# A change to a kernel

A Trainium2 kernel in Tile for eight cores. Each change is traced through the code before it is run; then its result is given, and at the end why.

## The inputs

From the reference program:

~~~python
kernel_name = 'mk_macaron_d1_jaxref_r4_876934'
~~~

The reference program's inputs, by name, type and shape, before any split over the cores:

~~~text
L0_attn_x: bfloat16 [2, 2048, 256]
L0_attn_W1_q: bfloat16 [512, 64]
L0_attn_W2_q: bfloat16 [512, 64]
L0_attn_W1_k: bfloat16 [256, 64]
L0_attn_W2_k: bfloat16 [256, 64]
L0_attn_W_v: bfloat16 [256, 256]
L0_attn_b_v: bfloat16 [256]
L0_attn_W_o: bfloat16 [256, 256]
L0_attn_b_o: bfloat16 [256]
L0_ffn_gate_w: bfloat16 [16, 256]
L0_ffn_gate_b: bfloat16 [16]
L0_ffn_We1: bfloat16 [16, 256, 128]
L0_ffn_be1: bfloat16 [16, 128]
L0_ffn_We2: bfloat16 [16, 128, 256]
L0_ffn_be2: bfloat16 [16, 256]
L0_ffn_We3: bfloat16 [16, 256, 128]
L0_ffn_be3: bfloat16 [16, 128]
L0_ffn_ws1: bfloat16 [256, 256]
L0_ffn_bs1: bfloat16 [256]
L0_ffn_ws2: bfloat16 [256, 256]
L0_ffn_bs2: bfloat16 [256]
L0_ffn_ws3: bfloat16 [256, 256]
L0_ffn_bs3: bfloat16 [256]
~~~

## The kernel

This version passes the check below. Parts that the changes do not touch are left out, as marked.

~~~python
import numpy as np
import ml_dtypes
import concourse.bass as bass
import concourse.tile as tile
# ... lines 5 to 10 stand in the diff
ET = mybir.EngineType
PAIRS = [(0, 1), (0, 2), (0, 3), (1, 2), (1, 3), (2, 3)]
JSIGN = [1, -1, 1, 1, -1, 1]
GROUPS8 = [list(range(8))]
C0, C1 = 272, 256
def input_shard_spec():
    return {"L0_attn_x": ("core_a", None, None)}
def head_of(g, cq):
    jp, ip = g // 2, g % 2
# ... lines 20 to 31 stand in the diff
            for i in range(4):
                for cc in range(6):
                    a, b = PAIRS[5 - cc if perm else cc]
                    roles = [(0, a), (1, b), (0, b), (1, a)]
                    if perm and JSIGN[cc] < 0:
# ... lines 37 to 48 stand in the diff
        f[:, i] = ((q >= 6 * i) & (q < 6 * i + 6)) * 6.0 ** -0.5
    f[:, 4:8] = 1.0
    f[:, 4] = 0.0
    f[:, 8] = q == 24
    f[:, 9] = 1e-5
    f[:, 10] = 0.5 * 17 * np.log(2.0)
    f[:, 11:15] = row[:, None] == 32 * np.arange(4)[None, :] + 16
    f[:, 16:144] = np.eye(128)
    return bf.astype(ml_dtypes.bfloat16), f
class K:
    def __init__(self, tc, ins, outs, ctx):
# ... lines 60 to 66 left out
        P = lambda name, bufs, **kw: ctx.enter_context(tc.tile_pool(name=name, bufs=bufs, **kw))
        self.cst = P("cst", 1)
        self.wk = P("wk", 2)
        self.exq = P("exq", 4)
        self.ps = P("ps", 2, space=bass.MemoryType.PSUM)
    def psA(self):
        return self.ps.tile([128, 2, 512], F32, name="A", tag="A", bufs=2)
    def psO(self):
        return self.ps.tile([128, 512], F32, name="O", tag="O", bufs=1)
    def psM(self, dt=F32):
        return self.ps.tile([128, 512 if dt == F32 else 1024], dt, name="M", tag="M", bufs=3)
    def load(self):
# ... lines 79 to 81 left out
        cb_d = nc.inline_tensor(bfn, name="cstb_dram")
        cf_d = nc.inline_tensor(fn, name="cstf_dram")
        self.xc = c.tile([128, 4, 256], BF, name="xc")
        self.xh = c.tile([128, 256], BF, name="xh")
        nc.vector.memset(self.xh[:], 0.0)
        x4 = x[0].rearrange("(T m r i) d -> T r m i d", m=4, r=4, i=32)
        ld = lambda eng, T: eng.dma_start(out=self.xc[:, T, :], in_=x4[T, bass.ds(r, 1)].rearrange("o m i d -> (o m) i d"))
        ld(nc.sync, 0)
        ld(nc.scalar, 1)
        nc.sync.dma_start(
            out=self.xh[1:16, :],
            in_=x[0, 127:127 + 15 * 128, :].rearrange("(m t) d -> m t d", t=128)[:, bass.ds(r * 32, 1), :].rearrange("m o d -> m (o d)"),
        )
        nc.scalar.dma_start(out=self.xh[0:1, :], in_=x[0][bass.ds((r * 32 + 127) % 128, 1), :])
# ... lines 96 to 112 stand in the diff
        nc.sync.dma_start(out=self.bst[0:16, :], in_=I["ffn_be1"][:, :])
# ... lines 114 to 120 stand in the diff
            for h in range(2):
                nc.gpsimd.dma_start(out=self.wnat[:, h, :, 64 * s:64 * s + 64],
                                    in_=I[f"attn_{nm}_q"][256 * h:256 * h + 256].rearrange("(p k) e -> p k e", k=2))
        self.wo = c.tile([128, 2, 256], BF, name="wo")
        nc.gpsimd.dma_start(out=self.wo[:], in_=I["attn_W_o"].rearrange("(k p) e -> p k e", k=2))
        self.ws1 = c.tile([128, 2, 256], BF, name="ws1")
        self.ws3 = c.tile([128, 2, 256], BF, name="ws3")
        self.ws2 = c.tile([128, 2, 256], BF, name="ws2")
        nc.sync.dma_start(out=self.ws1[:], in_=I["ffn_ws1"].rearrange("(p k) i -> p k i", k=2))
        nc.sync.dma_start(out=self.ws3[:], in_=I["ffn_ws3"].rearrange("(p k) i -> p k i", k=2))
        self.w1, self.w3, self.w2 = [], [], []
        for q in range(4):
            for nm, lst in (("1", self.w1), ("3", self.w3)):
                t = c.tile([128, 4, 2, 128], BF, name=f"w{nm}_{q}")
                nc.sync.dma_start(out=t[:], in_=I["ffn_We" + nm][4 * q:4 * q + 4].rearrange("e (p k) i -> p e k i", k=2))
                lst.append(t)
# ... lines 137 to 140 left out
            self.w2.append(t)
        self.be2a = c.tile([128, 256], BF, name="be2a")
        nc.vector.memset(self.be2a[:], 0.0)
        nc.sync.dma_start(out=self.be2a[0:16, :], in_=I["ffn_be2"][:, :])
        nc.sync.dma_start(out=self.be2a[16:17, :], in_=I["ffn_bs2"].rearrange("(o d) -> o d", o=1))
        self.wv = c.tile([128, 2, 256], BF, name="wv")
        nc.sync.dma_start(out=self.wv[:], in_=I["attn_W_v"].rearrange("(p k) e -> p k e", k=2))
        self.bv = c.tile([128, 2, 1], BF, name="bv")
        nc.sync.dma_start(out=self.bv[:], in_=I["attn_b_v"].rearrange("(k p o) -> p k o", k=2, o=1))
        self.bo = c.tile([128, 2], BF, name="bo")
        nc.sync.dma_start(out=self.bo[:], in_=I["attn_b_o"].rearrange("(p k) -> p k", k=2))
# ... lines 152 to 164 stand in the diff
            nc.gpsimd.memset(va[:], 0.0)
            nc.gpsimd.memset(va[:, :, :, 16:17], 1.0)
            self.va.append(va)
        nc.gpsimd.memset(self.cbt[1][:], 0.0)
        nc.gpsimd.memset(self.cbt[1][:, :, 16:17], 1.0)
    def prep_ffn(self):
        nc, c = self.nc, self.cst
        self.gT = c.tile([128, 2, 16], BF, name="gT")
        pt = self.psM(BF)
        for k in range(2):
            nc.tensor.transpose(pt[:, 16 * k:16 * k + 16], self.gnat[:, k::2], self.ident[0:16, 0:16])
        nc.vector.tensor_copy(self.gT[:].rearrange("p k e -> p (k e)"), pt[:, 0:32])
        pt = self.psM(BF)
        nc.tensor.transpose(pt[:, 0:36], self.bst[:, :], self.ident[0:36, 0:36])
        self.bias = c.tile([128, 36], F32, name="bias")
        nc.vector.tensor_copy(self.bias[:], pt[:, 0:36])
        self.mask = c.tile([128, 32], BF, name="mask")
        nc.vector.tensor_copy(self.mask[:], self.tri[:, bass.ds(self.r * 32, 32)])
        self.hm = c.tile([128, 1], F32, name="hm")
# ... lines 184 to 207 stand in the diff
                nc.tensor.matmul(pt[:, kc:kc + 1], lhsT=self.wo[:, hc, kc::2], rhs=self.bv[:, hc, :],
# ... lines 209 to 228 stand in the diff
        xt = c.tile([128, 5, 256], BF, name="l1x")
        for t in range(5):
            nc.vector.tensor_scalar(xt[:, t, :], src[t], rs[:, t:t + 1], nb[:, t:t + 1], ALU.mult, ALU.add)
        for dst, get in ((self.xn1, lambda t: xt[:, t, :]), (self.xT, lambda t: src[t])):
            for t in range(5):
                w = 16 if t == 0 else 128
                o = 0 if t == 0 else 128 * t - 112
                pt = self.psM(BF)
                for k in range(2):
# ... lines 238 to 268 stand in the diff
        if n % 128:
            starts = [0] + starts
        NT = len(starts)
        if bg:
            yield
        lg = self.psM()
        for ti, s in enumerate(starts):
            for k in range(2):
                nc.tensor.matmul(lg[:, 16 * ti:16 * ti + 16], lhsT=xn(k)[:, s:s + 128], rhs=self.gT[:, k, :],
                                 start=(ti == 0 and k == 0), stop=(k == 1), skip_group_check=True)
        T = lambda nm_, *sh: wk.tile([128, NT, *sh], F32, name=nm_, tag=f"{nm_}{NT}", bufs=1)
        V = nc.vector
        b16 = lambda ap: ap.unsqueeze(2).broadcast_to([128, NT, 16])
        lg3 = lg[:, 0:16 * NT].rearrange("p (t e) -> p t e", e=16)
        mx = T("g_mx")
        V.reduce_max(mx[:], lg3, axis=AX)
        ex = T("g_ex", 16)
        V.tensor_tensor(ex[:], lg3, b16(mx[:]), ALU.subtract)
        if bg:
            yield
            yield
        nc.scalar.activation(ex[:], ex[:], AF.Exp)
        sm = T("g_sm")
        V.reduce_sum(sm[:], ex[:], axis=AX)
        V.reciprocal(sm[:], sm[:])
        pr = T("g_pr", 16)
        V.tensor_tensor(pr[:], ex[:], b16(sm[:]), ALU.mult)
        sc = T("g_sc", 16)
        V.tensor_tensor(sc[:], pr[:], self.gb[:].unsqueeze(1).broadcast_to([128, NT, 16]), ALU.add)
# ... lines 298 to 300 left out
        V.tensor_tensor(m2, s2[:, :, :, 0], s2[:, :, :, 1], ALU.max)
        V.tensor_tensor(a2, s2[:, :, :, 0], s2[:, :, :, 1], ALU.add)
        t1 = T("g_t1", 4)[:].rearrange("p t g -> p (t g)")
        gs = T("g_gs", 4)[:].rearrange("p t g -> p (t g)")
        V.tensor_tensor(t1, m2[:, :, 0], m2[:, :, 1], ALU.add)
        V.tensor_tensor(gs, a2[:, :, 0], a2[:, :, 1], ALU.max)
        V.tensor_tensor(gs, gs, t1, ALU.max)
# ... lines 308 to 310 left out
        V.tensor_tensor(M[:], g2[:, :, :, 0], g2[:, :, :, 1], ALU.max)
        V.tensor_tensor(mm[:], g2[:, :, :, 0], g2[:, :, :, 1], ALU.min)
        th = T("g_th")
        th2 = T("g_th2")
        V.tensor_tensor(th[:], M[:, :, 0], M[:, :, 1], ALU.min)
        V.tensor_tensor(th2[:], mm[:, :, 0], mm[:, :, 1], ALU.max)
        V.tensor_tensor(th[:], th[:], th2[:], ALU.max)
        kp = T("g_kp", 4)
        V.tensor_tensor(kp[:], gs.rearrange("p (t g) -> p t g", g=4), th[:].unsqueeze(2).broadcast_to([128, NT, 4]), ALU.is_ge)
        V.tensor_scalar(kp[:], kp[:], -1.0, 1e30, ALU.add, ALU.mult)
        sc4 = sc[:].rearrange("p t (g f) -> p (t g) f", f=4)
        V.tensor_tensor(sc4, sc4, kp[:].rearrange("p t g -> p (t g)").unsqueeze(2).broadcast_to([128, NT * 4, 4]), ALU.add)
        t8 = T("g_t8", 8)
        for ti in range(NT):
            V.max(t8[:, ti, :], sc[:, ti, :])
        V.tensor_tensor(sc[:], sc[:], t8[:, :, 1:2].broadcast_to([128, NT, 16]), ALU.is_ge)
        V.tensor_tensor(cbt[:, 0:NT, 0:16], sc[:], pr[:], ALU.mult)
        if bg:
            for _ in range(4):
                yield
        cT = self.cst.tile([128, n], BF, name=f"cT{nm}")
        pt = self.psM(BF)
        for ti, s in enumerate(starts):
            nc.tensor.transpose(pt[:, 128 * ti:128 * ti + 128], cbt[:, ti, :], self.ident)
        h = n % 128
        if h:
            V.tensor_copy(cT[:, 0:h], pt[:, 0:h])
        V.tensor_copy(cT[:, h:n], pt[:, 128 * NT - (n - h):128 * NT])
        cdr = nc.dram_tensor(f"cdr{nm}", [16, n], BF)
        nc.sync.dma_start(out=cdr[:, :], in_=cT[0:16, :])
        parts = [(C0, 528)] if n == 528 else [(0, n)]
        self.cB = [None] if n == 528 else []
        for a, b in parts:
            cB = self.cst.tile([128, 16 * 272], BF, name=f"cB{nm}_{a}", tag="cB0" if nm == "g2" or (nm == "g1" and a == 0) else "cB1")
            cB = cB[:, 0:16 * (b - a)].rearrange("p (e t) -> p e t", e=16)
            nc.sync.dma_start(out=cB, in_=cdr[:, a:b].unsqueeze(0).broadcast_to([128, 16, b - a]))
            self.cB.append(cB)
        self.cT = cT
    def experts(self, e):
        if e < 16:
            q, f = e // 4, e % 4
            return (lambda k: self.w1[q][:, f, k, :], lambda k: self.w3[q][:, f, k, :], lambda k: self.w2[q][:, f, k::2],
                    self.bias[:, e:e + 1], self.bias[:, 16 + e:17 + e])
        s = e - 16
# ... lines 355 to 363 stand in the diff
        W2 = self.experts(e)[2]
        for k in range(2):
            self.nc.tensor.matmul(y[k], lhsT=W2(k), rhs=g, start=first and (k == 0 or not shared), stop=False, skip_group_check=True)
    def w2_end(self, y, cT):
        for k in range(2):
# ... lines 369 to 395 stand in the diff
                    nc.scalar.copy(cs, cp[:, 0:n])
                    nc.vector.tensor_tensor(w, w, cs, ALU.mult)
                else:
                    nc.vector.tensor_tensor(w, w, cB[:, e, :], ALU.mult)
            gs.append((e, w))
            if i >= LAG:
                self.w2_mm(y, shared, *gs[i - LAG][:1], gs[i - LAG][0] == 16, gs[i - LAG][1])
            yield
        for e, w in gs[18 - LAG:]:
            self.w2_mm(y, shared, e, e == 16, w)
        self.w2_end(y, cT)
        self.y = y
    def fb_h(self, xn, cB, wide):
# ... lines 409 to 414 left out
        for i, e in enumerate(self.ORDER):
            W1, W3, _, b1, b3 = self.experts(e)
            if wide:
                if i % 2 == 0:
                    t = self.psA()
                h = t[:, i % 2, :]
            else:
                h = self.psM()[:]
            for hi, W in ((0, W1), (1, W3)):
                for k in range(2):
                    nc.tensor.matmul(h[:, 256 * hi:256 * hi + n], lhsT=W(k), rhs=xn(k), start=(k == 0 and hi == 0),
                                     stop=(k == 1), skip_group_check=True)
            if wide:
                nc.scalar.activation(H1[:, i, :], h[:, 0:n], AF.Identity, bias=b1)
            else:
                nc.vector.tensor_scalar(H1[:, i, :], h[:, 0:n], b1, None, ALU.add)
            if e < 16:
                nc.vector.scalar_tensor_tensor(H3[:, i, :], h[:, 256:256 + n], b3, cB[:, e, :], ALU.add, ALU.mult)
            else:
                nc.vector.tensor_scalar(H3[:, i, :], h[:, 256:256 + n], b3, None, ALU.add)
            yield
    def fb_silu(self):
        nc = self.nc
        H1, H3 = self.H13
        self.tab(True)
        for a in range(0, 18, 9):
            nc.scalar.activation(H1[:, a:a + 9, :], H1[:, a:a + 9, :], AF.Silu)
        self.tab(False)
        for a in range(0, 18, 3):
# ... lines 444 to 450 stand in the diff
                yield
        self.w2_end(y, cT)
        self.y = y
    def resid(self, y, x, n, nm, bg=False):
        nc = self.nc
        x2 = self.cst.tile([128, 2, n], F32, name=nm)
# ... lines 457 to 468 stand in the diff
        for hi in range(2):
            p = self.psM()
            for half in range(2):
                a = 0
                for (Wt, xs) in srcs:
                    for k in range(2):
                        nc.tensor.matmul(p[:, 256 * half:256 * half + 256], lhsT=Wt[:, k, 2 * hi + half, :], rhs=xs(k),
# ... lines 476 to 520 stand in the diff
        if c == 0:
            self.halo = self.cst.tile([128, 2, 16], BF, name="halo")
            nc.vector.tensor_copy(self.halo[:], xn[:, :, 0:16])
# ... lines 524 to 536 stand in the diff
        kT = self.cst.tile([128, 8, 4, 32], BF, name=f"kT{c}")
        xa = self.cst.tile([128, 2, 8, 4, 32], BF, name=f"xa{c}", tag="xa")
        src = recv[:, bass.ds(self.b4, 4), :]
        nc.vector.tensor_scalar(kT[:], src[:, :, 0:256].rearrange("p r (m i) -> p m r i", i=32), self.e24, None, ALU.add)
        for k in range(2):
            nc.vector.tensor_copy(xa[:, k], src[:, :, 256 + 256 * k:512 + 256 * k].rearrange("p r (m i) -> p m r i", i=32))
        va = self.va[c]
        for mp in range(4):
            pv = self.psM()
            for mi in range(2):
                for k in range(2):
                    nc.tensor.matmul(pv[:, 256 * mi:256 * mi + 256], lhsT=xa[:, k, 2 * mp + mi].rearrange("p r i -> p (r i)"), rhs=self.wv[:, k, :],
                                     start=(k == 0 and mi == 0), stop=(k == 1), skip_group_check=True)
            nc.vector.tensor_copy(va[:, 2 * mp:2 * mp + 2, :, 0:16], pv[:].rearrange("p (m h d) -> p m h d", m=2, d=16))
        return kT
    def attn(self, c):
        nc, wk = self.nc, self.wk
        qp = self.qp[c]
# ... lines 555 to 558 left out
        steps = [(g, ms) for gp in range(2) for part in (packs[:d], packs[d:]) for g in (2 * gp, 2 * gp + 1) for ms in part]
        N = len(steps)
        Ss, Ps, Os = {}, {}, {}
        def widths(ms):
            o = 0
            for m in ms:
                q0 = max(0, 32 * (m - d))
                yield m, q0, 256 - q0, o
                o += 256 - q0
        def scores(i):
            g, ms = steps[i]
            jp, ip = g // 2, g % 2
            S = Ss[i] = self.psA()
            for m, q0, n, o in widths(ms):
                for jj in range(2):
                    j = 2 * jp + jj
                    nc.tensor.matmul(S[:, jj, 2 * o:2 * o + 2 * n].rearrange("p (a q) -> p a q", a=2),
                                     lhsT=self.kT[m // 8][32 * j:32 * j + 32, m % 8].rearrange("p r i -> p (r i)"),
                                     rhs=qp[32 * j:32 * j + 32, 2 * ip:2 * ip + 2, q0:256], start=True, stop=True)
        def expo(i):
            g, ms = steps[i]
            S = Ss.pop(i)
            w = 2 * sum(n for _, _, n, _ in widths(ms))
            P = Ps[i] = self.exq.tile([128, 2, 512], BF, name="P", tag="P")
            nc.scalar.activation(P[:, :, 0:w], S[:, :, 0:w], AF.Exp)
            for m, q0, n, o in widths(ms):
                if m >= d:
                    pv = P[:, :, 2 * o:2 * o + 2 * n].rearrange("p a (b q) -> p a b q", b=2)[:, :, :, 0:32]
                    nc.vector.tensor_tensor(pv, pv, self.mask[:].unsqueeze(1).unsqueeze(1).broadcast_to([128, 2, 2, 32]), ALU.min)
        def pv(i):
            g, ms = steps[i]
            P = Ps.pop(i)
            if ms is packs[0] and g % 2 == 0:
                Os[0] = self.psO()
            O = Os[0][:, 256 * (g % 2):256 * (g % 2) + 256]
            for m, q0, n, o in widths(ms):
                for cq in range(4):
                    nc.tensor.matmul(O[32 * cq:32 * cq + 32, q0:256], lhsT=self.va[m // 8][:, m % 8, head_of(g, cq), :],
                                     rhs=P[:, cq // 2, 2 * o + n * (cq % 2):2 * o + n * (cq % 2) + n],
                                     start=(m == 0 and g % 2 == 0), stop=(ms is packs[-1] and m == ms[-1]),
                                     tile_position=(0, 32 * cq), skip_group_check=True)
            if ms is packs[-1]:
                Ob = wk.tile([128, 256], F32, name="Ob", tag="Ob")
                nc.vector.tensor_copy(Ob[:], O)
                todo.append(lambda: den(g, Ob))
        def den(g, Ob):
            db = self.psM()
            for t in range(2):
                nc.tensor.matmul(db[:, 256 + 4 * t:260 + 4 * t], lhsT=Ob[:, 128 * t:128 * t + 128], rhs=self.dsel,
                                 start=(t == 0), stop=True, skip_group_check=True)
            rd = wk.tile([128, 8], F32, name="rd", tag="rd")
            nc.vector.reciprocal(rd[:], db[:, 256:264])
            rb = wk.tile([128, 256], F32, name="rb", tag="rb", bufs=1)
            nc.vector.tensor_copy(rb[:].rearrange("p (t d) -> p t d", d=32), rd[:].unsqueeze(2).broadcast_to([128, 8, 32]))
            todo.append(lambda: norm(g, Ob, db, rb))
        def norm(g, Ob, db, rb):
            for t in range(2):
                nc.tensor.matmul(db[:, 128 * t:128 * t + 128], lhsT=rb[:, 128 * t:128 * t + 128],
                                 rhs=self.identf, start=False, stop=True, skip_group_check=True)
            nc.vector.tensor_tensor(at[:, g, :], Ob[:], db[:, 0:256], ALU.mult)
# ... lines 619 to 621 left out
        for i in range(N):
# ... lines 623 to 629 left out
            yield
        pv(N - 1)
        while todo:
            todo.pop(0)()
    def out_proj(self, c, at, x2):
        nc = self.nc
        h = 16 if c == 0 else 0
        x3 = self.cst.tile([128, 2, 256], F32, name=f"x3_{c}")
        for k in range(2):
            po = self.psM()
            for g in range(4):
                nc.tensor.matmul(po[:, 0:256], lhsT=self.wop[:, g, k::2], rhs=at[:, g, :], start=(g == 0), stop=(g == 3))
            nc.vector.scalar_tensor_tensor(x3[:, k, :], po[:, 0:256], self.bot[:, k:k + 1], x2[:, k, h:h + 256], ALU.add, ALU.add)
        xb = self.wk.tile([128, 2 * 272], BF, name="r_b", tag="r_b")[:, 0:512].rearrange("p (k t) -> p k t", k=2)
        nc.vector.tensor_copy(xb, x3[:])
        return x3, xb
    def finish(self, c, y, x3):
        nc, tc = self.nc, self.tc
        x4 = self.wk.tile([128, 2, 256], BF, name="x4", tag="x4", bufs=1)
        for k in range(2):
            nc.vector.scalar_tensor_tensor(x4[:, k, :], y[k], 0.5, x3[:, k, :], ALU.mult, ALU.add)
        yield
        ob = self.cst.tile([128, 2, 128, 2], BF, name=f"ob{c}")
        pt = self.psM(BF)
        for t in range(2):
            for k in range(2):
                nc.tensor.transpose(pt[:, 256 * t + 128 * k:256 * t + 128 * k + 128], x4[:, k, 128 * t:128 * t + 128], self.ident)
        for t in range(2):
            nc.vector.tensor_copy(ob[:, t].rearrange("p d k -> p k d"), pt[:, 256 * t:256 * t + 256].rearrange("p (k d) -> p k d", k=2))
        ev = self.cst.tile([128, 6144], BF, name=f"ev{c}", tag="r0" if c else "r1")[:, 0:4096].rearrange("p (s f) -> p s f", s=8)
        obf = ob[:].rearrange("p t d k -> p (t d k)")
        with tc.collective(replica_groups=GROUPS8, shared_outs=[ev], sems=1) as cc:
            (s,) = cc.sems
            cc.remote_dma_broadcast_einops(ev, obf, remote_sem=s, repeat="R p f -> S p R f")
            cc.wait_inc(s, 16, acquire=[ev])
        o6 = self.out.rearrange("b (t m r i) d -> t b m i r d", t=4, m=4, r=4, i=32)
        for b in range(2):
            for t in range(2):
# ... lines 668 to 686 stand in the diff
        for _ in range(5):
            yield
        yield from self.fb_h(lambda k: xn[:, k, :], cB, False)
        yield
        yield
        self.fb_silu()
        yield
        yield
        yield
        yield from self.fb_w2(cT[:])
        yield
        yield from self.finish(0, self.y, x3)
    @staticmethod
    def drain(gen):
        for _ in gen:
            pass
    def run(self):
        nc, tc = self.nc, self.tc
        self.qp, self.kT, self.x2 = {}, {}, {}
        with tc.manual_schedule(engines={ET.Activation, ET.PE}):
            self.load()
            self.body()
# ... lines 709 to 742 stand in the diff
        self.drain(self.ffn_direct(lambda k: xn[:, k, :], 256, self.cT[:], self.cB[0], late=True))
        self.drain(self.finish(1, self.y, x3))
def kernel(tc, ins, outs):
    import contextlib
    with contextlib.ExitStack() as ctx:
        K(tc, ins, outs, ctx).run()
~~~

## The check

Each version is built for the chip and then run in the instruction-level simulator with its race detector on. The run must end, and the outputs must be finite and agree with the reference within bounds. A version can fail by a data race, a semaphore race, a deadlock, NaN or inf, wrong values, a read of memory that it has not written, or a refusal by the build. The simulator fills memory that was never written with NaN and refuses most reads of bytes that still belong to an earlier tile. Tile gives a tile its slot at its first write; tiles of one tag take their slots in the order in which the code first writes them, while other ready work may be reordered; a deadlock over slots is found when the kernel is built.

## Change 1, to the kernel above

~~~diff
--- before.py
+++ after.py
@@ -5,6 +5,7 @@
 from concourse import mybir
 BF = mybir.dt.bfloat16
 F32 = mybir.dt.float32
+I32 = mybir.dt.int32
 AF = mybir.ActivationFunctionType
 ALU = mybir.AluOpType
 AX = mybir.AxisListType.X
@@ -20,12 +21,13 @@
     jj, ii = cq // 2, cq % 2
     return 4 * (2 * jp + jj) + 2 * ip + ii
 def const_tables():
-    bf = np.zeros((128, 128 * 3 + 1024 + 256), np.float32)
+    bf = np.zeros((128, 400 + 1024 + 256), np.float32)
     bf[:, 0:128] = np.eye(128)
     row = np.arange(128)
     grp = np.where(row % 32 < 24, (row // 32) * 4 + (row % 32) // 6, -1 - row)
-    bf[:, 128:256] = (grp[:, None] == grp[None, :]) * (grp[:, None] >= 0)
-    bf[:, 256:384] = np.where(row[None, :] >= row[:, None], 3.0e38, 0.0)
+    bf[:, 128:144] = grp[:, None] == np.arange(16)[None, :]
+    bf[:, 144:272] = 1.0 / 256.0
+    bf[:, 272:400] = np.where(row[None, :] >= row[:, None], 3.0e38, 0.0)
     for wk, perm in ((0, False), (1, True)):
         sel = np.zeros((128, 4, 128), np.float32)
         for j in range(4):
@@ -37,12 +39,12 @@
                         roles = roles[2:] + roles[:2]
                     for ty, (s, f) in enumerate(roles):
                         sel[64 * s + 16 * j + 4 * i + f, ty, 32 * j + 6 * i + cc] = 1.0
-        bf[:, 384 + 512 * wk:896 + 512 * wk] = sel.reshape(128, 512)
+        bf[:, 400 + 512 * wk:912 + 512 * wk] = sel.reshape(128, 512)
     for ip in range(2):
         for cq in range(4):
             for d in range(16):
                 src = 16 * (4 * (cq // 2) + 2 * ip + cq % 2) + d
-                bf[src, 1408 + 128 * ip + 32 * cq + d] = 1.0
+                bf[src, 1424 + 128 * ip + 32 * cq + d] = 1.0
     f = np.zeros((128, 144), np.float32)
     q = row % 32
     for i in range(4):
@@ -96,17 +98,17 @@
         ld(nc.sync, 2)
         ld(nc.scalar, 3)
         self.tab(False)
-        cb = c.tile([128, 1664], BF, name="cstb")
+        cb = c.tile([128, 1680], BF, name="cstb")
         cf = c.tile([128, 144], F32, name="cstf")
-        nc.gpsimd.dma_start(out=cb[:, 0:384], in_=cb_d[:, 0:384])
+        nc.gpsimd.dma_start(out=cb[:, 0:400], in_=cb_d[:, 0:400])
         nc.gpsimd.dma_start(out=cf[:], in_=cf_d[:, :])
         self.gnat = c.tile([16, 256], BF, name="gnat")
         nc.scalar.dma_start(out=self.gnat[:], in_=I["ffn_gate_w"][:, :])
         self.gb = c.tile([128, 16], BF, name="gb")
         nc.scalar.dma_start(out=self.gb[:], in_=I["ffn_gate_b"].rearrange("(o e) -> o e", o=1).broadcast_to([128, 16]))
-        self.ident, self.G, self.tri = cb[:, 0:128], cb[:, 128:256], cb[:, 256:384]
-        self.selq, self.selk = cb[:, 384:896], cb[:, 896:1408]
-        self.selo = [cb[:, 1408:1536], cb[:, 1536:1664]]
+        self.ident, self.GH, self.ones, self.tri = cb[:, 0:128], cb[:, 128:144], cb[:, 144:272], cb[:, 272:400]
+        self.selq, self.selk = cb[:, 400:912], cb[:, 912:1424]
+        self.selo = [cb[:, 1424:1552], cb[:, 1552:1680]]
         self.im, self.hm4, self.e24 = cf[:, 0:4], cf[:, 4:8], cf[:, 8:9]
         self.eps, self.lnsc, self.dsel, self.identf = cf[:, 9:10], cf[:, 10:11], cf[:, 11:15], cf[:, 16:144]
         self.bst = c.tile([36, 128], BF, name="bst")
@@ -114,7 +116,7 @@
         nc.sync.dma_start(out=self.bst[16:32, :], in_=I["ffn_be3"][:, :])
         nc.gpsimd.dma_start(out=self.bst[32:34, :], in_=I["ffn_bs1"].rearrange("(s i) -> s i", s=2))
         nc.gpsimd.dma_start(out=self.bst[34:36, :], in_=I["ffn_bs3"].rearrange("(s i) -> s i", s=2))
-        nc.gpsimd.dma_start(out=cb[:, 384:1664], in_=cb_d[:, 384:1664])
+        nc.gpsimd.dma_start(out=cb[:, 400:1680], in_=cb_d[:, 400:1680])
         self.wnat = c.tile([128, 3, 2, 128], BF, name="wnat")
         for s, nm in ((0, "W1"), (1, "W2")):
             nc.gpsimd.dma_start(out=self.wnat[:, 2, :, 64 * s:64 * s + 64], in_=I[f"attn_{nm}_k"].rearrange("(p k) e -> p k e", k=2))
@@ -152,13 +154,13 @@
         self.cbt = [c.tile([128, 5, 128], BF, name=f"cbt{w}") for w in range(2)]
         self.warm = c.tile([128, 512], BF, name="warm")
         nc.vector.memset(self.warm[:], 0.0)
-        self.ones = c.tile([128, 128], BF, name="ones")
-        nc.vector.memset(self.ones[:], 1.0 / 256.0)
         nc.vector.memset(self.cbt[0][:], 0.0)
         nc.vector.memset(self.cbt[0][:, :, 16:17], 1.0)
-        for i in range(16):
-            wp = self.psA()
-            nc.tensor.matmul(wp[:, 0, 0:512], lhsT=self.ones[:], rhs=self.warm[:], start=True, stop=True)
+        self.rbk = [c.tile([128, 2, 128], F32, name=f"rbk{w}") for w in range(2)]
+        for w in range(2):
+            nc.vector.memset(self.rbk[w][:], 0.0)
+        for i in range(12):
+            self.dummy(self.psA()[:, 0, :])
         self.va = []
         for ch in range(2):
             va = c.tile([128, 8, 16, 32], BF, name=f"va{ch}")
@@ -184,24 +186,29 @@
         nc.vector.tensor_copy(self.hm[:], self.hm4[:, bass.ds(self.r, 1)])
     def prep_attn(self):
         nc, c = self.nc, self.cst
-        self.W = []
-        for w in range(3):
+        self.W = {}
+        for w in (2, 0, 1):
             Wt = c.tile([128, 2, 4, 128], BF, name=f"Wext{w}")
             pt = self.psM(BF)
             for k in range(2):
                 nc.tensor.transpose(pt[:, 128 * k:128 * k + 128], self.wnat[:, w, k, :], self.ident)
             nt = self.wk.tile([128, 256], BF, name="natT", tag="natT")
-            nc.scalar.copy(nt[:], pt[:, 0:256])
+            nc.vector.tensor_copy(nt[:], pt[:, 0:256])
+            yield
             for k in range(2):
                 pm = self.psM()
                 nc.tensor.matmul(pm[:], lhsT=nt[:, 128 * k:128 * k + 128], rhs=self.selk if w == 2 else self.selq, start=True, stop=True)
-                nc.scalar.copy(Wt[:, k].rearrange("p a b -> p (a b)"), pm[:])
-            self.W.append(Wt)
+                (nc.scalar.copy if k else nc.vector.tensor_copy)(Wt[:, k].rearrange("p a b -> p (a b)"), pm[:])
+                yield
+            self.W[w] = Wt
         self.wop = c.tile([128, 4, 256], BF, name="wop")
-        for g in range(4):
+        for gp in range(2):
             pm = self.psM()
-            nc.tensor.matmul(pm[:, 0:256], lhsT=self.selo[g % 2], rhs=self.wo[:, g // 2, :], start=True, stop=True)
-            nc.scalar.copy(self.wop[:, g, :], pm[:, 0:256])
+            for ip in range(2):
+                nc.tensor.matmul(pm[:, 256 * ip:256 * ip + 256], lhsT=self.selo[ip], rhs=self.wo[:, gp, :],
+                                 start=(ip == 0), stop=True, skip_group_check=True)
+            nc.scalar.copy(self.wop[:, 2 * gp:2 * gp + 2, :], pm[:].rearrange("p (a b) -> p a b", a=2))
+            yield
         pt = self.psM()
         for kc in range(2):
             for hc in range(2):
@@ -209,20 +216,34 @@
                                  start=(hc == 0), stop=(hc == 1))
         self.bot = c.tile([128, 2], F32, name="bot")
         nc.vector.tensor_tensor(self.bot[:], pt[:, 0:2], self.bo[:], ALU.add)
+    def dummy(self, dst):
+        self.nc.tensor.matmul(dst, lhsT=self.warm[:, 0:128], rhs=self.warm[:], start=True, stop=True, skip_group_check=True)
+    def rsqrt(self, x, w):
+        V = self.nc.vector
+        y = self.wk.tile([128, w], F32, name="rs_y", tag=f"rs_y{w}")
+        t = self.wk.tile([128, w], F32, name="rs_t", tag=f"rs_t{w}")
+        V.tensor_scalar(y[:].bitcast(I32), x[:].bitcast(I32), 1, None, ALU.logical_shift_right)
+        V.tensor_scalar(y[:].bitcast(I32), y[:].bitcast(I32), -1, 0x5F3759DF, ALU.mult, ALU.add)
+        for _ in range(2):
+            V.tensor_tensor(t[:], y[:], y[:], ALU.mult)
+            V.tensor_tensor(t[:], t[:], x[:], ALU.mult)
+            V.tensor_scalar(t[:], t[:], -0.5, 1.5, ALU.mult, ALU.add)
+            V.tensor_tensor(y[:], y[:], t[:], ALU.mult)
+        return y
     def tab(self, silu):
-        self.nc.scalar.preload_act_table_set("silu_and_others" if silu else "natural_log_exp_and_others")
+        self.nc.scalar.preload_act_table_set("silu_and_others" if silu else "exp_and_others")
     def ln1(self):
         nc, wk, c = self.nc, self.wk, self.cst
         st = c.tile([128, 5, 6], F32, name="l1st")
         mv = c.tile([128, 5, 2], F32, name="l1mv")
-        rs = c.tile([128, 5], F32, name="l1rs")
         nb = c.tile([128, 5], F32, name="l1nb")
         src = [self.xh[:]] + [self.xc[:, t, :] for t in range(4)]
         for t in range(5):
             nc.vector.bn_stats(st[:, t, :], src[t])
             nc.vector.bn_aggr(mv[:, t, :], st[:, t, :])
-        nc.scalar.activation(rs[:], mv[:, :, 1], AF.Ln, bias=self.eps)
-        nc.scalar.activation(rs[:], rs[:], AF.Exp, scale=-0.5)
+        xe = c.tile([128, 5], F32, name="l1xe")
+        nc.vector.tensor_scalar(xe[:], mv[:, :, 1], 1e-5, None, ALU.add)
+        rs = self.rsqrt(xe, 5)
         nc.vector.scalar_tensor_tensor(nb[:], mv[:, :, 0], -1.0, rs[:], ALU.mult, ALU.mult)
         self.xT = c.tile([128, 2, 528], BF, name="xT")
         self.xn1 = c.tile([128, 2, 528], BF, name="xn1")
@@ -238,31 +259,46 @@
                     nc.tensor.transpose(pt[:, w * k:w * k + w], get(t)[0:w, k::2], self.ident[0:w, 0:w])
                 eng = nc.vector.tensor_copy if dst is self.xn1 else nc.scalar.copy
                 eng(dst[:, :, o:o + w], pt[:, 0:2 * w].rearrange("p (k t) -> p k t", k=2))
-    def ln_T(self, xb, xsrc, n, name, bg=False):
+    def ln_T(self, xb, xsrc, n, name, act=False):
         nc = self.nc
         mean = self.psM()
         for k in range(2):
-            nc.tensor.matmul(mean[:, 0:n], lhsT=self.ones[:], rhs=xb[:, k, :], start=(k == 0), stop=(k == 1))
-        yield
+            nc.tensor.matmul(mean[:, 0:n], lhsT=self.ones, rhs=xb[:, k, :], start=(k == 0), stop=(k == 1))
         d = self.wk.tile([128, 2 * 272], F32, name="ln_d", tag="ln_d")[:, 0:2 * n].rearrange("p (k t) -> p k t", k=2)
         nc.vector.tensor_tensor(d, xsrc, mean[:, 0:n].unsqueeze(1).broadcast_to([128, 2, n]), ALU.subtract)
+        yield
         sq = self.wk.tile([128, 2 * 272], BF, name="ln_sq", tag="ln_sq")[:, 0:2 * n].rearrange("p (k t) -> p k t", k=2)
-        if bg:
+        if act:
+            nc.scalar.activation(sq, d, AF.Square)
+        else:
             nc.vector.tensor_tensor(sq, d, d, ALU.mult)
-            yield
-        else:
-            nc.scalar.activation(sq, d, AF.Square)
+        yield
+        h = n % 128
+        tl = ([(0, h)] if h else []) + [(s, 128) for s in range(h, n, 128)]
+        NT = len(tl)
         var = self.psM()
-        for k in range(2):
-            nc.tensor.matmul(var[:, 0:n], lhsT=self.ones[:], rhs=sq[:, k, :], start=(k == 0), stop=(k == 1))
-        for _ in range(3 if bg else 1):
-            yield
-        rs = self.wk.tile([128, 272], F32, name="ln_rs", tag="ln_rs")[:, 0:n]
-        nc.scalar.activation(rs, var[:, 0:n], AF.Ln, bias=self.eps)
-        nc.scalar.activation(rs, rs, AF.Exp, scale=-0.5)
+        for ti, (s, w) in enumerate(tl):
+            for k in range(2):
+                nc.tensor.matmul(var[0:w, ti:ti + 1], lhsT=sq[:, k, s:s + w], rhs=self.ones[:, 0:1],
+                                 start=(ti == 0 and k == 0), stop=(k == 1), skip_group_check=True)
+        xe = self.wk.tile([128, NT], F32, name="ln_xe", tag=f"ln_xe{NT}")
+        if h:
+            nc.vector.memset(xe[:, 0:1], 1.0)
+            nc.vector.tensor_scalar(xe[0:h, 0:1], var[0:h, 0:1], 1e-5, None, ALU.add)
+        nc.vector.tensor_scalar(xe[:, NT - 2:NT], var[:, NT - 2:NT], 1e-5, None, ALU.add)
+        rs = self.rsqrt(xe, NT)
+        rb = self.wk.tile([128, NT, 128], F32, name="ln_rb", tag=f"ln_rb{NT}", bufs=1)
+        nc.gpsimd.tensor_copy(rb[:], rs[:].unsqueeze(2).broadcast_to([128, NT, 128]))
+        yield
+        yield
+        yield
+        rsb = self.psM()
+        for ti, (s, w) in enumerate(tl):
+            nc.tensor.matmul(rsb[:, s:s + w], lhsT=rb[0:w, ti, :], rhs=self.identf[0:w, 0:w], start=(ti == 0), stop=True, skip_group_check=True)
         xn = self.cst.tile([128, 2, n], BF, name=name)
-        nc.vector.tensor_tensor(xn[:], d, rs.unsqueeze(1).broadcast_to([128, 2, n]), ALU.mult)
+        nc.vector.tensor_tensor(xn[:], d, rsb[:, 0:n].unsqueeze(1).broadcast_to([128, 2, n]), ALU.mult)
         self.xn = xn
+        yield
     def gate(self, xn, n, cbt, nm, bg=False):
         nc, wk = self.nc, self.wk
         starts = list(range(n % 128, n, 128))
@@ -355,9 +391,9 @@
         return (lambda k: self.ws1[:, k, 128 * s:128 * s + 128], lambda k: self.ws3[:, k, 128 * s:128 * s + 128],
                 lambda k: self.ws2[:, s, k::2], self.bias[:, 32 + s:33 + s], self.bias[:, 34 + s:35 + s])
     ORDER = [16, 17] + list(range(16))
-    def y_tiles(self, n):
+    def y_tiles(self, n, y_in_O):
         if n <= 256:
-            t = self.psM()
+            t = self.psO() if y_in_O else self.psM()
             return [t[:, 0:n], t[:, 256:256 + n]], True
         return [self.psO()[:, 0:n], self.psM()[:, 0:n]], False
     def w2_mm(self, y, shared, e, first, g):
@@ -369,27 +405,32 @@
             self.nc.tensor.matmul(y[k], lhsT=self.be2a[:, k::2], rhs=cT, start=False, stop=True, skip_group_check=True)
     def ffn_direct(self, xn, n, cT, cB, late=False):
         nc, wk = self.nc, self.wk
-        y, shared = self.y_tiles(n)
+        y, shared = self.y_tiles(n, True)
+        tA = [self.psA(), self.psA()]
+        bank = lambda j: tA[(j % 4) // 2][:, j % 2, :]
         if late:
             WB = self.cst.tile([128, 6144], BF, name="f_wb", tag="r1")
         gs = []
         LAG = 10 if late else 3
         for i, e in enumerate(self.ORDER):
             W1, W3, _, b1, b3 = self.experts(e)
-            h = self.psA()
+            if n <= 256:
+                h = [bank(i)[:, 0:n], bank(i)[:, 256:256 + n]]
+            else:
+                h = [bank(2 * i)[:, 0:n], bank(2 * i + 1)[:, 0:n]]
             for hi, W in ((0, W1), (1, W3)):
                 for k in range(2):
-                    nc.tensor.matmul(h[:, hi, 0:n], lhsT=W(k), rhs=xn(k), start=(k == 0), stop=(k == 1))
+                    nc.tensor.matmul(h[hi], lhsT=W(k), rhs=xn(k), start=(k == 0 and (hi == 0 or n > 256)), stop=(k == 1), skip_group_check=True)
             if e < 16 and cB is None:
                 cp = self.psM()
                 nc.tensor.matmul(cp[:, 0:n], lhsT=self.ident[:, e:e + 1].broadcast_to([128, 128]), rhs=cT, start=True, stop=True)
             s1 = wk.tile([128, 272], BF, name="f_s", tag="f_s", bufs=3)[:, 0:n]
-            nc.scalar.activation(s1, h[:, 0, 0:n], AF.Silu, bias=b1)
+            nc.scalar.activation(s1, h[0], AF.Silu, bias=b1)
             if not late:
                 w = wk.tile([128, 272], BF, name="f_w", tag="f_w", bufs=6)[:, 0:n]
             else:
                 w = WB[:, 256 * i:256 * i + 256]
-            nc.vector.scalar_tensor_tensor(w, h[:, 1, 0:n], b3, s1, ALU.add, ALU.mult)
+            nc.vector.scalar_tensor_tensor(w, h[1], b3, s1, ALU.add, ALU.mult)
             if e < 16:
                 if cB is None:
                     cs = wk.tile([128, 272], BF, name="f_c", tag="f_c", bufs=3)[:, 0:n]
@@ -444,7 +485,7 @@
             (nc.gpsimd if a % 2 else nc.vector).tensor_tensor(H3[:, a:a + 3, :], H1[:, a:a + 3, :], H3[:, a:a + 3, :], ALU.mult)
     def fb_w2(self, cT):
         H3 = self.H13[1]
-        y, shared = self.y_tiles(256)
+        y, shared = self.y_tiles(256, False)
         for i, e in enumerate(self.ORDER):
             self.w2_mm(y, shared, e, e == 16, H3[:, i, :])
             if i % 3 == 2:
@@ -457,12 +498,9 @@
         xb = self.wk.tile([128, 2 * 272], BF, name="r_b", tag="r_b")[:, 0:2 * n].rearrange("p (k t) -> p k t", k=2)
         for k in range(2):
             nc.vector.scalar_tensor_tensor(x2[:, k, :], y[k], 0.5, x[:, k, :], ALU.mult, ALU.add)
-            if bg:
-                nc.gpsimd.tensor_copy(xb[:, k, :], x2[:, k, :])
-            else:
-                nc.scalar.copy(xb[:, k, :], x2[:, k, :])
+            nc.gpsimd.tensor_copy(xb[:, k, :], x2[:, k, :])
         return x2, xb
-    def ext_norm(self, srcs, out, bg=False):
+    def ext_norm(self, srcs, out, which, act=False):
         nc, wk = self.nc, self.wk
         nt = len(srcs) * 2
         pr = []
@@ -476,45 +514,53 @@
                                          start=(a == 0 and half == 0), stop=(a == nt - 1), skip_group_check=True)
                         a += 1
             a = wk.tile([128, 256], F32, name="e_a", tag="e_a", bufs=2)
-            if not bg:
-                yield
-            (nc.vector.tensor_copy if bg else nc.scalar.copy)(a[:], p[:, 0:256])
-            m = wk.tile([128, 256], F32, name="e_m", tag="e_m", bufs=4)
+            (nc.scalar.copy if act else nc.vector.tensor_copy)(a[:], p[:, 0:256])
+            m = wk.tile([128, 256], F32, name="e_m", tag="e_m", bufs=2)
             nc.vector.tensor_tensor(m[:], a[:], p[:, 256:512], ALU.mult)
             pr.append(m)
-        L = wk.tile([128, 256], F32, name="e_L", tag="e_L", bufs=2)
+            yield
+        L = wk.tile([128, 256], F32, name="e_L", tag="e_L", bufs=1)
         nc.vector.tensor_tensor(L[:], pr[0][:], pr[1][:], ALU.subtract)
         sq = wk.tile([128, 256], BF, name="e_sq", tag="e_sq", bufs=2)
-        if bg:
-            nc.vector.tensor_tensor(sq[:], L[:], L[:], ALU.mult)
+        if act:
+            nc.scalar.activation(sq[:], L[:], AF.Square)
         else:
-            yield
-            nc.scalar.activation(sq[:], L[:], AF.Square)
+            nc.gpsimd.tensor_tensor(sq[:], L[:], L[:], ALU.mult)
+        yield
         yield
         n2 = self.psM()
-        nc.tensor.matmul(n2[:, 0:256], lhsT=self.G, rhs=sq[:], start=True, stop=True)
-        rn = wk.tile([128, 256], F32, name="e_rn", tag="e_rn", bufs=2)
-        nc.vector.tensor_scalar(rn[:], n2[:, 0:256], 1e-24, 2.0 ** 17, ALU.max, ALU.mult)
-        for _ in range(5 if bg else 1):
-            yield
-        nc.scalar.activation(rn[:], rn[:], AF.Ln)
-        nc.scalar.activation(rn[:], rn[:], AF.Exp, scale=-0.5, bias=self.lnsc)
-        nc.vector.tensor_tensor(out, L[:], rn[:], ALU.mult)
-    def qkv_send(self, c, xn, bg=False):
+        for t in range(2):
+            nc.tensor.matmul(n2[:, 16 * t:16 * t + 16], lhsT=sq[:, 128 * t:128 * t + 128], rhs=self.GH,
+                             start=(t == 0), stop=True, skip_group_check=True)
+        xe = wk.tile([128, 32], F32, name="e_xe", tag="e_xe")
+        nc.vector.tensor_scalar(xe[:], n2[:, 0:32], 1e-24, None, ALU.max)
+        rn = self.rsqrt(xe, 32)
+        rb = self.rbk[which]
+        nc.gpsimd.tensor_copy(rb[:].rearrange("p t (j q) -> p (t j) q", q=32)[:, :, 0:24].rearrange("p a (i c) -> p a i c", c=6),
+                              rn[:].rearrange("p (a i) -> p a i", i=4).unsqueeze(3).broadcast_to([128, 8, 4, 6]))
+        yield
+        yield
+        yield
+        rsb = self.psM()
+        for t in range(2):
+            nc.tensor.matmul(rsb[:, 128 * t:128 * t + 128], lhsT=rb[:, t, :], rhs=self.identf, start=(t == 0), stop=True, skip_group_check=True)
+        nc.vector.tensor_tensor(out, L[:], rsb[:, 0:256], ALU.mult)
+        yield
+    def qkv_send(self, c, xn, act):
         nc, tc, wk = self.nc, self.tc, self.wk
         h = 16 if c == 0 else 0
         pay = self.cst.tile([128, 768], BF, name=f"pay{c}")
         xo = xn[:, :, h:h + 256]
         nc.gpsimd.tensor_copy(pay[:, 256:768].rearrange("p (k t) -> p k t", k=2), xo)
         xs = lambda k: xn[:, k, h:h + 256]
-        yield from self.ext_norm([(self.W[2], xs)], pay[:, 0:256], bg)
+        yield from self.ext_norm([(self.W[2], xs)], pay[:, 0:256], 0, act)
         recv = self.cst.tile([128, 6144], BF, name=f"recv{c}", tag=f"r{c}")[:].rearrange("p (s f) -> p s f", s=8)
         with tc.collective(replica_groups=GROUPS8, shared_outs=[recv], sems=1) as cc:
             (s,) = cc.sems
             cc.remote_dma_broadcast_einops(recv, pay[:], remote_sem=s, repeat="R p f -> S p R f")
             cc.wait_inc(s, 16, acquire=[recv])
         self.recv = recv
-    def q_ext(self, c, xn, bg=False):
+    def q_ext(self, c, xn, act):
         nc, wk = self.nc, self.wk
         h = 16 if c == 0 else 0
         xs = lambda k: xn[:, k, h:h + 256]
@@ -524,13 +570,13 @@
             nc.vector.tensor_scalar(self.halo[:, :, 0:1], self.halo[:, :, 0:1], self.hm[:], None, ALU.mult)
         xp = wk.tile([128, 2, 8, 32], BF, name="xp", tag="xp")
         for k in range(2):
-            nc.vector.tensor_copy(xp[:, k, :, 1:32], xs(k).rearrange("p (m i) -> p m i", i=32)[:, :, 0:31])
-        nc.vector.tensor_copy(xp[:, :, :, 0], self.halo[:, :, 8 * c:8 * c + 8])
+            nc.gpsimd.tensor_copy(xp[:, k, :, 1:32], xs(k).rearrange("p (m i) -> p m i", i=32)[:, :, 0:31])
+        nc.gpsimd.tensor_copy(xp[:, :, :, 0], self.halo[:, :, 8 * c:8 * c + 8])
         lq = wk.tile([128, 256], F32, name="lq", tag="lq")
-        yield from self.ext_norm([(self.W[0], xs), (self.W[1], lambda k: xp[:, k].rearrange("p m i -> p (m i)"))], lq[:], bg)
+        yield from self.ext_norm([(self.W[0], xs), (self.W[1], lambda k: xp[:, k].rearrange("p m i -> p (m i)"))], lq[:], 1, act)
         qp = self.cst.tile([128, 4, 256], BF, name=f"qp{c}")
         for i in range(4):
-            (nc.gpsimd if bg else nc.vector).tensor_scalar(qp[:, i, :], lq[:], self.im[:, i:i + 1], None, ALU.mult)
+            nc.gpsimd.tensor_scalar(qp[:, i, :], lq[:], self.im[:, i:i + 1], None, ALU.mult)
         self.qp[c] = qp
     def kv_recv(self, c, recv):
         nc = self.nc
@@ -668,19 +714,23 @@
                 for m in range(4):
                     eng = nc.sync if (c == 0 or m % 2 == 0) else nc.scalar
                     eng.dma_start(out=o6[2 * c + t, b, m], in_=ev[32 * m:32 * m + 32, 4 * b:4 * b + 4, 256 * t:256 * t + 256])
-    def chain(self, c, xb, x2, n, recv):
-        yield from self.ln_T(xb, x2[:], n, f"xn2_{c}")
+    def chain(self, c, recv, act):
+        a, b = ((0, C0), (C0, 528))[c]
+        x2, xb = self.resid(self.y, self.xT[:, :, a:b], b - a, f"x2_{c}")
+        self.x2[c] = x2
+        yield
+        yield
+        yield from self.ln_T(xb, x2[:], b - a, f"xn2_{c}", act)
         xn = self.xn
-        yield from self.qkv_send(c, xn)
+        yield from self.qkv_send(c, xn, act)
         recv[c] = self.recv
-        yield from self.q_ext(c, xn)
+        yield from self.q_ext(c, xn, act)
     def bg_second(self):
         yield
         x3, xb = self.out_proj(0, self.at0, self.x2[0])
         yield
-        yield from self.ln_T(xb, x3[:], 256, "xn3_0", bg=True)
+        yield from self.ln_T(xb, x3[:], 256, "xn3_0")
         xn = self.xn
-        yield
         yield from self.gate(lambda k: xn[:, k, :], 256, self.cbt[1], "g2", bg=True)
         cT, cB = self.cT, self.cB[0]
         yield
@@ -709,34 +759,37 @@
     def body(self):
         self.prep_ffn()
         self.ln1()
-        self.prep_attn()
         self.drain(self.gate(lambda k: self.xn1[:, k, :], 528, self.cbt[0], "g1"))
         cT1, cB1 = self.cT, self.cB
         recv = {}
         self.tab(True)
-        ch = []
-        for c, (a, b) in enumerate(((0, C0), (C0, 528))):
-            xn = lambda k, a=a, b=b: self.xn1[:, k, a:b]
-            for i, _ in enumerate(self.ffn_direct(xn, b - a, cT1[:, a:b], cB1[c])):
-                if c == 1 and i in (4, 7):
-                    next(ch[0])
-            self.x2[c], xb = self.resid(self.y, self.xT[:, :, a:b], b - a, f"x2_{c}", bg=c == 0)
-            ch.append(self.chain(c, xb, self.x2[c], b - a, recv))
+        prep = self.prep_attn()
+        for i, _ in enumerate(self.ffn_direct(lambda k: self.xn1[:, k, 0:C0], C0, cT1[:, 0:C0], None)):
+            if i >= 2:
+                next(prep, None)
+        self.drain(prep)
+        ch0 = self.chain(0, recv, True)
+        next(ch0)
+        for i, _ in enumerate(self.ffn_direct(lambda k: self.xn1[:, k, C0:528], 256, cT1[:, C0:528], cB1[1])):
+            next(ch0, None)
+        self.drain(ch0)
         self.tab(False)
-        while ch:
-            ch = [g for g in ch if next(g, 0) is None]
+        ch1 = self.chain(1, recv, False)
+        next(ch1)
         self.kT[0] = self.kv_recv(0, recv[0])
-        for i, _ in enumerate(self.attn(0)):
-            if i == 5:
-                self.kT[1] = self.kv_recv(1, recv[1])
+        for _ in self.attn(0):
+            next(ch1, None)
+        self.drain(ch1)
         self.at0 = self.at
         bg = self.bg_second()
-        for _ in self.attn(1):
+        for i, _ in enumerate(self.attn(1)):
+            if i == 6:
+                self.kT[1] = self.kv_recv(1, recv[1])
             next(bg, None)
         at1 = self.at
         self.drain(bg)
         x3, xb = self.out_proj(1, at1, self.x2[1])
-        self.drain(self.ln_T(xb, x3[:], 256, "xn3_1"))
+        self.drain(self.ln_T(xb, x3[:], 256, "xn3_1", True))
         xn = self.xn
         self.drain(self.gate(lambda k: xn[:, k, :], 256, self.cbt[0], "g3"))
         self.tab(True)
~~~

### Trace

1. Hunks in order.
 - Constants: `G` (128 columns) becomes `GH` (16 columns). `ones` moves into `cb`, which grows from 1664 to 1680 columns, and later offsets shift by 16.
 - Warm-up: 12 `dummy` matmuls into tag A. New persistent `rbk[0..1]`, zeroed.
 - `prep_attn` becomes a generator on tag M; `W` becomes a dict.
 - `rsqrt` replaces Ln/Exp. New tags `rs_y*`, `rs_t*`.
 - `ln_T`: variance as columns `var[0:w, ti]`, then `rb`, then `rsb`.
 - `y_tiles`: y may use tag O. `ffn_direct` holds two A tiles as four banks.
 - `ext_norm`: group norms token-major, `e_m` and `e_L` with fewer buffers.
 - `chain` and `body`: resid moves into the chain, and the chains are woven into the FFN and attention loops.

2. Table columns. 0:128 identity, 128:144 `GH`, 144:272 ones, 272:400 tri, 400:912 `selq`, 912:1424 `selk`, 1424:1680 `selo`. The writers use 400 + 512·wk and 1424 + 128·ip, ending at 1680. The DMAs cover 0:400 and 400:1680. Every slice has a writer under its new name, and 1/256 is exact in bf16. Closed.

3. `rsqrt` on VectorE. Does fp32 arithmetic on int32 spoil the seed? The shift by 1 stands in its own instruction, in raw-bit form. The second instruction does `-1` and `+ 0x5F3759DF` in fp32, which the Trainium skill's VectorE page calls exact only below 2^24. Values near 1.6e9 round to a multiple of 128, a relative seed change near 1e-5. Two Newton rounds take the usual 0.2 % seed error to about 5e-6. The floor 1e-24 gives y near 1e12, y·y near 1e24, all finite. The old 2^17 factor cancelled against `lnsc`, so the new form without it is equal. Closed.

4. `ext_norm`. `n2[:, 16t:16t+16]` has tokens on partitions and 4j+i on columns. Both matmuls have M=128, so the first start clears all quadrants, and t=1 overwrites clear columns. The copy into `rb` maps (t j), i, c to 32j+6i+c; lanes 24..31 stay zero from the memset. `rsb` transposes back through `identf` with K=128. GpSimd touches only SBUF operands. `e_m` with 2 buffers holds exactly `pr[0]` and `pr[1]`, and the k and q calls run one after the other. Closed.

5. `ffn_direct` banks. For n=272, trip 0 uses banks 0 and 1, trip 1 banks 2 and 3, trip 17 banks 2 and 3; each half starts its own bank by `n > 256`. For n=256, trip i uses bank i%4, with columns 0:256 and 256:512. Only hi=0 starts, with M=128, so hi=1 finds clear bits and overwrites. WAR against ACT and VectorE on a reused bank lies within one tile, which Tile orders. Closed.

6. Slots. PSUM is 2·2 + 1 + 3 = 8 banks. In the first FFN y takes O plus one M, leaving two M for `cp` and `prep`; `prep` keeps no M tile over a yield. `next(prep)` runs at trips 2..17, and 11 yields finish by trip 13. Resid for c=0 is issued by `next(ch0)` before the second FFN first writes its O. Resid for c=1 runs before `attn(0)` writes O. Chain tiles in M are read before each yield, while attention keeps at most `db` between `den` and `norm`. No cycle appears.

7. Late `kv_recv(1)` at i == 6 of `attn(1)`. The definition of `packs` and `d` is left out. If d is 8 for c=1, a pack with m < 8 spans 512 columns, and 8 packs times 2 heads groups give 16 steps before m = 8 is scored. Trip 6 then precedes the first use of `kT[1]`. On the printed lines nothing contradicts that.

8. ch0 counting. Yields: 2 in `chain`, 6 in `ln_T`, 8 and 8 in the two `ext_norm` calls, 24 in all. One is taken first, 18 in the loop, the rest by `drain`. `recv[0]` is set before `kv_recv(0)`. Closed.

9. `ln_T` for n=272. h = 16, so `tl` = [(0,16), (16,128), (144,128)]. The matmul is `nc.tensor.matmul(var[0:w, ti:ti + 1], lhsT=sq[:, k, s:s + w], ... start=(ti == 0 and k == 0)`. The only start has ti=0, w=16, so M=16 and the output is partitions 0:16. Which written-bits does it clear? The Trainium skill's PSUM page says a first matmul clears the whole 2 KiB bank, but only on the 32-partition quadrants that its output writes. Here that is partitions 0..31.
 Next, ti=1, k=0 writes partitions 0..127 of column 1 with start False. On partitions 0..31 the bits are clear, so it overwrites. On partitions 32..127 the bits are whatever the bank's last tile left. ti=2 does the same with column 2.

10. Are those old bits set? The M banks were last used by `cp[:, 0:n]` with M=128 (n=272), by `y[1]` of 272 columns, and then by `mean[:, 0:n]`. Each sets columns 0..271 in all four quadrants. `cp` runs at trips 2..17 of the first FFN, `mean` just before. Whichever of the three M slots `var` takes, columns 1 and 2 carry set bits above partition 31, unless the slot is one last touched by `bot`, whose last start leaves column 1 set alone. Several `cp` tiles after trip 13 make that unlikely. So the variance matmul adds onto bytes of an earlier tile: a gate weight, an expert sum or a mean.

11. Does another line rescue it? No memset of `var` precedes the matmuls, and no other start touches the bank before `nc.vector.tensor_scalar(xe[:, NT - 2:NT], var[:, NT - 2:NT], ...)`, which reads all 128 partitions. For n=256, h=0 and the first w is 128, so c=1 and the later calls are clean. The companion `rsb` has M=128 at ti=0 (`lhsT=rb[0:w, ti, :]`, K=16), so its start clears all quadrants. Only the first chain's `var` is affected.

12. How it shows. The accumulating matmul itself reads words on partitions 32..127 that the new `var` tile never wrote and that still belong to the earlier tile in that bank. The simulator follows the written-bits and refuses such a read, so a refusal comes before any output is compared. If the old words were instead simply added, the variance of 96 tokens in each of two blocks would be off, by an amount that depends on the old tile; a `cp` column can be zero for an unselected expert, so the numeric damage could differ by core.

13. Weighing. The `var` start is the one fault found, met on every schedule during the second FFN. Forecast: the accumulation onto another tile's bytes is refused; wrong values are the second possibility. Some chance of passing remains if the simulator's start clears the whole bank over all partitions.

Verdict before the run: it reads memory that it has not written, or goes out of bounds (chance of passing: 23 in 100).

### Result

The version read memory that it had not written, or went out of bounds.

~~~text
concourse.bass_interp.WorkerFailure: Worker process crashed during simulation: 1 (exit code 1), 2 (exit code 1), 3 (exit code 1), 4 (exit code 1), 5 (exit code 1), 6 (exit code 1), 7 (exit code 1), 8 (exit code 1)
Worker 1 raised RuntimeError: Attempt to read data for psum tensor M_771 (id: 63) accessed memory that's potentially conflicting with
- M_700 (line 79, id: 58)
(The other workers' er
~~~

## Trying a fix

Step 9 found it: likely M_771 (id 63) is the 272-token `var`, whose 16-column start leaves old bits over M_700 (line 79, id 58). The rest of the message is cut. A repair needs a first start covering all quadrants; a 128-token block supplies it.

~~~diff
--- before.py
+++ after.py
@@ -278,8 +278,8 @@
         NT = len(tl)
         var = self.psM()
-        for ti, (s, w) in enumerate(tl):
+        for ti, (s, w) in reversed(list(enumerate(tl))):
             for k in range(2):
                 nc.tensor.matmul(var[0:w, ti:ti + 1], lhsT=sq[:, k, s:s + w], rhs=self.ones[:, 0:1],
-                                 start=(ti == 0 and k == 0), stop=(k == 1), skip_group_check=True)
+                                 start=(ti == NT - 1 and k == 0), stop=(k == 1), skip_group_check=True)
         xe = self.wk.tile([128, NT], F32, name="ln_xe", tag=f"ln_xe{NT}")
         if h:
~~~

The first matmul now writes column `NT - 1` on 128 partitions, so its start clears the bank in all four quadrants. Columns 1 and 0 then overwrite at k=0 and add at k=1. No tile or slot count changes, and TensorE keeps this order. The main risk is a later fault hidden so far, such as wrong values from `rsqrt` or a `kT[1]` needed before trip 6; the printed lines show neither. Chance of passing: 85 in 100.

The patched version passed the check.

The run confirms that the refused read is gone and that `var` was the tile behind the message; the patched version was not run on a chip. The patch cures the fault: the same matmuls run in reverse block order, and the start now has M=128. No part of the change and no overlap in the code is given up. In the cause, "16-column start" fits only the stationary operand; the output is `var[0:w, ti:ti + 1]`, one column on 16 partitions. The try's "A repair needs a first start covering all quadrants" is too strict. `start=(k == 0)` for every block would serve too: a start clears bits and not data, and each column is finished before the next one begins, as in the matmuls behind `bot`. No other printed place needs mending.

## Why change 1 failed

The Trainium skill's PSUM page gives the deciding rule: a first matmul clears written-bits over its whole bank, but only on the 32-partition quadrants it writes.

Before the change, `var[:, 0:n]` was produced with all of `ones` as the stationary operand. M was 128 for every `n`, so the start at k=0 cleared all four quadrants.

A chip would be harmed too: it would raise no error and add stale data into the variances of tokens 32..127 of both 128-token blocks, wherever a bit is set (not run).

The trace in hindsight. The forecast before the first run was right, by the right cause; steps 9 and 10 decided it.

Step 3 misplaces a number: a Newton round turns a relative error e into about 1.5 e², so 0.2 % is the error after one round, not that of the seed, which is about 3.4 %. The result after two rounds, about 5e-6, stands.

Step 10 left open which tile had held the slot; the message confirms an earlier M tile. Step 7 rested on the left-out `packs` and `d`; the patched version keeps that late `kv_recv` and passes, which settles it.

To carry over. When one start is shared by several column groups in a PSUM bank, check that the starting matmul writes every 32-partition quadrant the later ones write; a short first block, such as 16 tokens, clears only its own quadrant.
